# Earlier load of the layer-0 weights, later unpacking of the layer-1 edge list, and new PSUM banks for the layer-0 transposes

A Trainium2 kernel in raw Bass, reviewed for correctness before it was run.

## The reference

~~~python
import numpy as np
import jax
import jax.numpy as jnp
def _softmax(x, axis=-1):
    return jax.nn.softmax(x, axis=axis)
def _gelu(x):
    return jax.nn.gelu(x, approximate=True)
def _silu(x):
    return jax.nn.silu(x)
def _sigmoid(x):
    return jax.nn.sigmoid(x)
def _layernorm(x, axis=-1, eps=1e-05):
    m = jnp.mean(x, axis=axis, keepdims=True)
    v = jnp.var(x, axis=axis, keepdims=True)
    return (x - m) / jnp.sqrt(v + eps)
def _scatter_add(tgt, idx, src, axis=0):
    return tgt.at[idx].add(src)
def _segment_sum(src, seg, n):
    return jax.ops.segment_sum(src, seg, n)
kernel_name = 'mk_gnn_resnorm_d2_gnn_r8_466ef2'
def setup_inputs(seed: int=0):
    np.random.seed(seed)
    _w = jnp.asarray
    def _rec_inputs():
        import jax
        import jax.numpy as jnp
        _gk = jax.random.key(seed)
        x = -0.0002117 + 1 * jax.random.normal(jax.random.fold_in(_gk, 1), (6250, 512), jnp.float32)
        _s = jax.random.randint(jax.random.fold_in(_gk, 2), (50000,), 0, 6250, jnp.int32)
        _d = jax.random.randint(jax.random.fold_in(_gk, 3), (50000,), 0, 6250, jnp.int32)
        _loop = jnp.arange(6250, dtype=jnp.int32)
        src = jnp.concatenate([_s, _d, _loop])
        dst = jnp.concatenate([_d, _s, _loop])
        _o = jnp.argsort(dst, stable=True)
        src = src[_o]
        dst = dst[_o]
        return (x, src, dst)
    x, src, dst = _rec_inputs()
    def _L0_gnn_setup():
        import jax, jax.numpy as jnp
        import numpy as np
        N_NODES = 6250
        key = jax.random.key(seed)
        ks = jax.random.split(key, 5)
        d_in, d_out = (512, 512)
        n_edges = 100000
        x = jax.random.normal(ks[0], (N_NODES, d_in), dtype=jnp.float32)
        edge_index = jax.random.randint(ks[1], (2, n_edges), 0, N_NODES, dtype=jnp.int64)
        s = 1.0 / np.sqrt(d_in)
        W_l = jax.random.uniform(ks[2], (d_out, d_in), dtype=jnp.float32, minval=-s, maxval=s)
        b_l = jax.random.uniform(ks[3], (d_out,), dtype=jnp.float32, minval=-s, maxval=s)
        W_r = jax.random.uniform(ks[4], (d_out, d_in), dtype=jnp.float32, minval=-s, maxval=s)
        return {'x': x, 'edge_index': edge_index, 'W_l': W_l, 'b_l': b_l, 'W_r': W_r}
    _L0_gnn_all = _L0_gnn_setup()
    _L0_gnn_in = {k: v for k, v in _L0_gnn_all.items() if k in ('W_l', 'b_l', 'W_r')}
    del _L0_gnn_all
    def _L1_gnn_setup():
        import jax, jax.numpy as jnp
        import numpy as np
        N_NODES = 1250
        N_EDGES = 20000
        DIM = 512
        LN_EPS = 1e-05
        key = jax.random.key(seed)
        ks = jax.random.split(key, 6)
        scale = 1.0 / np.sqrt(DIM)
        h = jax.random.normal(ks[0], (N_NODES, DIM), dtype=jnp.float32)
        edge_index = jax.random.randint(ks[1], (2, N_EDGES), 0, N_NODES, dtype=jnp.int32)
        W_self = jax.random.normal(ks[2], (DIM, DIM), dtype=jnp.float32) * scale
        b_self = jnp.zeros((DIM,), dtype=jnp.float32)
        W_neigh = jax.random.normal(ks[3], (DIM, DIM), dtype=jnp.float32) * scale
        b_neigh = jnp.zeros((DIM,), dtype=jnp.float32)
        ln_gamma = jnp.ones((DIM,), dtype=jnp.float32)
        ln_beta = jnp.zeros((DIM,), dtype=jnp.float32)
        return {'h': h, 'edge_index': edge_index, 'W_self': W_self, 'b_self': b_self, 'W_neigh': W_neigh, 'b_neigh': b_neigh, 'ln_gamma': ln_gamma, 'ln_beta': ln_beta}
    _L1_gnn_all = _L1_gnn_setup()
    _L1_gnn_in = {k: v for k, v in _L1_gnn_all.items() if k in ('W_self', 'b_self', 'W_neigh', 'b_neigh', 'ln_gamma', 'ln_beta')}
    del _L1_gnn_all
    return {'x': x, 'src': src, 'dst': dst, 'L0_gnn_W_l': _L0_gnn_in['W_l'], 'L0_gnn_b_l': _L0_gnn_in['b_l'], 'L0_gnn_W_r': _L0_gnn_in['W_r'], 'L1_gnn_W_self': _L1_gnn_in['W_self'], 'L1_gnn_b_self': _L1_gnn_in['b_self'], 'L1_gnn_W_neigh': _L1_gnn_in['W_neigh'], 'L1_gnn_b_neigh': _L1_gnn_in['b_neigh'], 'L1_gnn_ln_gamma': _L1_gnn_in['ln_gamma'], 'L1_gnn_ln_beta': _L1_gnn_in['ln_beta']}
def reference(x, src, dst, L0_gnn_W_l, L0_gnn_b_l, L0_gnn_W_r, L1_gnn_W_self, L1_gnn_b_self, L1_gnn_W_neigh, L1_gnn_b_neigh, L1_gnn_ln_gamma, L1_gnn_ln_beta):
    import jax
    import jax.numpy as jnp
    def _L0_gnn_ref(x, edge_index, W_l, b_l, W_r):
        import jax, jax.numpy as jnp
        import numpy as np
        N_NODES = 6250
        x_l = x @ W_l.T + b_l
        src, dst = (edge_index[0], edge_index[1])
        agg = jax.ops.segment_sum(x_l[src], dst, num_segments=N_NODES)
        deg = jax.ops.segment_sum(jnp.ones_like(src, dtype=x.dtype), dst, num_segments=N_NODES)
        out_l = agg / jnp.maximum(deg, 1.0)[:, None]
        out_r = x @ W_r.T
        return out_l + out_r
    def _L1_gnn_ref(h, edge_index, W_self, b_self, W_neigh, b_neigh, ln_gamma, ln_beta):
        import jax, jax.numpy as jnp
        import numpy as np
        N_NODES = 1250
        N_EDGES = 20000
        DIM = 512
        LN_EPS = 1e-05
        n = h.shape[0]
        src = edge_index[0]
        dst = edge_index[1]
        msg = h[dst] @ W_neigh.T + b_neigh
        neigh = jax.ops.segment_sum(msg, src, num_segments=n)
        deg = jax.ops.segment_sum(jnp.ones(src.shape, h.dtype), src, num_segments=n)
        deg = jnp.maximum(deg, 1.0)
        neigh = neigh / deg[:, None]
        out = jax.nn.relu(h @ W_self.T + b_self + neigh)
        x = h + out
        mean = jnp.mean(x, axis=-1, keepdims=True)
        var = jnp.mean(jnp.square(x - mean), axis=-1, keepdims=True)
        return (x - mean) * jax.lax.rsqrt(var + LN_EPS) * ln_gamma + ln_beta
    edge_index = jnp.stack([src, dst])
    x = _layernorm(x + _L0_gnn_ref(x, edge_index, L0_gnn_W_l, L0_gnn_b_l, L0_gnn_W_r), axis=-1)
    x = _layernorm(x + _L1_gnn_ref(x, edge_index, L1_gnn_W_self, L1_gnn_b_self, L1_gnn_W_neigh, L1_gnn_b_neigh, L1_gnn_ln_gamma, L1_gnn_ln_beta), axis=-1)
    return x
_drawn_inputs = setup_inputs
def setup_inputs(seed=0):
    import zlib
    import numpy as np
    out = dict(_drawn_inputs(seed))
    spreads = {'L1_gnn_b_self': (0.0, 0.268),
     'L1_gnn_b_neigh': (0.0, 0.27),
     'L1_gnn_ln_gamma': (1.0, 0.2),
     'L1_gnn_ln_beta': (0.0, 0.1)}
    factors = {}
    for name, (base, spread) in spreads.items():
        noise = np.random.default_rng([zlib.crc32(name.encode()), seed]).standard_normal(out[name].shape)
        drawn = base * np.exp(spread * noise) if base else spread * noise
        out[name] = jnp.asarray(drawn.astype(out[name].dtype))
    for name, factor in factors.items():
        out[name] = (out[name] * factor).astype(out[name].dtype)
    return out
~~~

## The kernel before

This version passed the check below.

Parts that the change does not touch are left out, as marked.

~~~python
import concourse.bass as bass
from concourse import mybir
from contextlib import ExitStack
P = 128
def gnn_two_layers(nc, x, src, dst, w_l_t, b_l, w_r_t, w_self_t, b_self, w_neigh_t, b_neigh, gamma, beta, out):
    f32, f16, bf16, i32 = mybir.dt.float32, mybir.dt.float16, mybir.dt.bfloat16, mybir.dt.int32
    ALU, ACT, AX = mybir.AluOpType, mybir.ActivationFunctionType, mybir.AxisListType
    ds = bass.ds
    N, D = x.shape
    E = src.shape[0]
    T = -(-N // P)
    LAST = N - (T - 1) * P
    KC = D // P
    U = 16
    H = U // 2
    EC = -(-(-(-E // P)) // U) * U
    EFULL, EREST = E // EC, E - E // EC * EC
    GROUP = (2, 1)
    GROUPS = [-(-(-(-E // (P * g)) + T - 1) * g // U) * U // g for g in GROUP]
    assert all((E + T * (P * g - 1)) // (P * g) <= n for n, g in zip(GROUPS, GROUP))
    CHUNKS = [n * g for n, g in zip(GROUPS, GROUP)]
    WIN = P * GROUP[0]
    NWIN = -(-E // WIN)
    WB = 4
    WP = NWIN // WB
    WREST = E - (NWIN - 1) * WIN
    assert WB * WP == NWIN and GROUPS[0] <= 512 and NWIN + T - 1 <= GROUPS[0]
    CW = max(CHUNKS)
    EPS = 1e-5
    GB = 8
    SB = 8
    PB = 4
    TW = 2 * D + 4
    XS = 14
    HS = 10
    assert D ** 0.5 * 2 ** HS < 65504
    BATCH = 7
    NOWHERE = 8191
# ... lines 39 to 41 left out
    with ctx:
        def sb(name, shape, dt):
            return ctx.enter_context(nc.sbuf_tensor(name, shape, dt))
        def sem(name):
            return ctx.enter_context(nc.semaphore(name))
# ... lines 47 to 85 left out
        MB = PB
        RB = (3, 2)
        ACT_CLEARS = 4
        RANKING = CHUNKS[0] // U - EC // U
        RIDE = U // GROUP[0]
        AHEAD = T - RANKING * RIDE
        assert 1 <= AHEAD <= MB
        HC = EC // 2
        MARK = 2.0 ** 18
# ... lines 95 to 112 left out
        HB = 4
        PAIR = [0, 1, 2] * 5 + [1]
# ... lines 115 to 127 left out
        PICK = 2 * KC * D // P
        vec = [where[:, :, :].bitcast(f32).rearrange("p a c -> p (a c)")[:, k * D:(k + 1) * D] for k in range(3)]
        vec += [edges[:, :, :].bitcast(f32).rearrange("p a c -> p (a c)")[:, k * D:(k + 1) * D] for k in range(2)]
        OB = 4
# ... lines 132 to 135 left out
        res_tab = rows[:, 6:8, :]
        mean_nb = flat[:, 0:2 * D].rearrange("p (b d) -> p b d", b=2)
        t_nb = flat[:, 2 * D:4 * D].rearrange("p (b d) -> p b d", b=2)
        t_own = flat[:, 4 * D:6 * D].rearrange("p (b d) -> p b d", b=2)
        r, y = flat[:, 6 * D:7 * D], flat[:, 7 * D:8 * D]
        hin, uout, h_t = (flat[:, k * D:(k + 1) * D] for k in (8, 7, 0))
        part_t = [flat[:, 0:D], flat[:, D:2 * D], w_b[:, 2, :], w_b[:, 3, :]]
        junk = [a[:, :, :].rearrange("p a c -> p (a c)").bitcast(bf16) for a in (put1, put2)]
        rr = [flat[:, 2 * D:3 * D], spot[:, :, :].rearrange("p a c -> p (a c)").bitcast(f32)]
        yy = [flat[:, 3 * D:4 * D], flat[:, 4 * D:5 * D], apart[:, :, :].rearrange("p a c -> p (a c)").bitcast(f32),
              onehot[:, :, :].rearrange("p a c -> p (a c)").bitcast(f32)]
        hb = flat[:, 5 * D:9 * D].rearrange("p (b d) -> p b d", b=OB)
        hbout = flat[:, 2 * D:3 * D]
        assert 9 * D <= 6 * EC
        bias_of = w_b[:, 0, :], w_b[:, 1, :]
        u_in = [a[:, 0:D] if a.dtype == f32 else a[:, 0:D].bitcast(f32) for a in (g_loc[0], g_idx[0], g_loc[1], g_idx[1])]
        sum_a, nm_a, sq_a, sd_a, rs_a = (sb(f"{n}_a", [P, OB], f32) for n in ("sum", "nm", "sq", "sd", "rs"))
        sum_b, nm_b, sq_b, sd_b, rs_b, nb_b = (sb(f"{n}_b", [P, OB], f32) for n in ("sum", "nm", "sq", "sd", "rs", "nb"))
# ... lines 154 to 157 left out
        ps = ctx.enter_context(nc.psum_tensor("ps", [P, 8, 512], f32))
        tables = [nc.dram_tensor(f"table{l}", [T * P, TW], f16, kind="Internal").ap() for l in range(2)]
        h_dram = nc.dram_tensor("h_scratch", [T * P, D], f32, kind="Internal").ap()
        u_dram = nc.dram_tensor("u_scratch", [T * P, D], f32, kind="Internal").ap()
        hb_dram = nc.dram_tensor("hb_scratch", [T * P, D], f32, kind="Internal").ap()
# ... lines 163 to 169 left out
        s_const = sem("s_const")
        s_w = sem("s_w")
        v = sem("v")
        s_scale = sem("s_scale")
# ... lines 174 to 187 left out
        v_gen = sem("v_gen")
        lists = {0: {}, 1: {}}
        for l in range(2):
            for name in ("mask", "used", "max", "cs", "cscol", "cscp", "past", "starts", "tile", "spot", "where", "put", "placed",
                         "list"):
                lists[l][name] = sem(f"s_{name}{l}")
        s_idx = sem("s_idx")
        s_ring = sem("s_ring")
# ... lines 196 to 203 left out
        s_tr = sem("s_tr")
        s_tc = sem("s_tc")
        s_proj = sem("s_proj")
        s_var = sem("s_var")
# ... lines 208 to 242 left out
        XG = 12
# ... lines 244 to 249 left out
        def stored(layer, t, k):
            n = (t - k) // 2 + 1
            return 32 * n if layer == 0 else 32 * slot_tiles(2, k) + 16 * n
        def loaded(layer, t, k):
            return 16 * (layer * slot_tiles(OB, k) + (t - k) // OB + 1)
# ... lines 255 to 266 left out
        def _(sp):
# ... lines 268 to 274 left out
                for p0, p1 in ((0, 96), (96, WP - 1)):
                    sp.dma_start(win_i[a][p0:p1, WB - 1, :],
                                 given[(WB - 1) * n + p0 * WIN:(WB - 1) * n + p1 * WIN].rearrange(
                                     "(p j) -> p j", j=WIN)).then_inc(s_wins, 16)
                sp.dma_start(win_i[a][WP - 1:WP, WB - 1, 0:WREST],
                             given[(NWIN - 1) * WIN:E].rearrange("(p j) -> p j", p=1)).then_inc(s_wins, 16)
            for k in range(4):
                sp.dma_start(acc[:, k * XG:(k + 1) * XG, 0:D],
                             x[k * XG * P:(k + 1) * XG * P, :].rearrange("(t p) d -> p t d", p=P)).then_inc(s_x[k], 16)
            sp.dma_start(acc[0:LAST, T - 1, 0:D], x[(T - 1) * P:N, :]).then_inc(s_x[4], 16)
            with sp.Fori(0, T // BATCH) as i:
                for k in range(BATCH):
                    sp.wait_ge(s_high, BATCH * i + k + 1)
                    sp.wait_ge(s_low, BATCH * i + k + 1)
                    sp.wait_ge(s_tail, BATCH * i + k + 1)
                    sp.dma_start(tables[0][ds((BATCH * i + k) * P, P), :], rows[:, k, :]).then_inc(s_tab[k], 16)
            for layer in range(2):
                wa, wb = ((w_l_t, w_r_t), (w_neigh_t, w_self_t))[layer]
                if layer:
                    sp.wait_ge(s_proj, T)
                else:
                    sp.wait_ge(lists[1]["placed"], EC)
                    for n, a in enumerate((b_l, b_self, b_neigh, gamma, beta)):
                        sp.dma_start(vec[n], a.rearrange("(o d) -> o d", o=1).to_broadcast([P, D])).then_inc(s_vec, 16)
                sp.dma_start(w_a[:], wa.rearrange("(k p) n -> p k n", p=P)).then_inc(s_w, 16)
                sp.dma_start(w_b[:], wb.rearrange("(k p) n -> p k n", p=P)).then_inc(s_w, 16)
                source = (x, h_dram)[layer]
                target = (h_dram, out)[layer]
                def load(t, k, n=P):
                    sp.dma_start(own[0:n, k, :], source[ds(t * P, n), :] if not isinstance(t, int)
                                 else source[t * P:t * P + n, :]).then_inc(s_own[k], 16)
                    if layer == 1:
                        sp.dma_start(u_in[k], u_dram[ds(t * P, P), :] if not isinstance(t, int)
                                     else u_dram[t * P:t * P + P, :]).then_inc(s_uin[k], 16)
                        sp.dma_start(hb[:, k, :], hb_dram[ds(t * P, P), :] if not isinstance(t, int)
                                     else hb_dram[t * P:t * P + P, :]).then_inc(s_hbin[k], 16)
                def tile(t, k):
                    rows_of = (lambda a: a[t * P:t * P + n, :]) if isinstance(t, int) else (lambda a: a[ds(t * P, n), :])
                    if layer == 0:
                        n = P
                        sp.wait_ge(s_res, t + 1)
                        sp.dma_start(rows_of(target), res[:, k % 2, :]).then_inc(s_st[k % 2], 16)
                        sp.dma_start(rows_of(tables[1]), res_tab[:, k % 2, :]).then_inc(s_st[k % 2], 16)
                    else:
                        n = LAST if isinstance(t, int) and t == T - 1 else P
                        if not isinstance(t, int) or t + OB < T:
                            sp.wait_ge(s_y, t + 1)
# ... lines 322 to 325 left out
                    if not isinstance(t, int) or t + OB < T:
                        last = isinstance(t, int) and t + OB == T - 1
                        load(t + OB, k, LAST if last else P)
                if layer == 1:
                    for k in range(2):
                        sp.wait_ge(s_st[k], stored(0, T - 1 - (T - 1 - k) % 2, k))
                    def side(t):
                        sp.dma_start(hin, h_dram[t * P:t * P + P, :] if isinstance(t, int)
                                     else h_dram[ds(t * P, P), :]).then_inc(s_lin, 16)
                    def side_store(t):
                        sp.wait_ge(s_lev, t + 1)
                        sp.dma_start(u_dram[t * P:t * P + P, :] if isinstance(t, int)
                                     else u_dram[ds(t * P, P), :], uout).then_inc(s_lst, 16)
                    def beta_store(t):
                        sp.wait_ge(s_lhb, t + 1)
                        sp.dma_start(hb_dram[t * P:t * P + P, :] if isinstance(t, int)
                                     else hb_dram[ds(t * P, P), :], hbout).then_inc(s_hst, 16)
                    side(0)
                    with sp.Fori(1, T) as t:
# ... lines 345 to 359 left out
        def _(pool):
# ... lines 361 to 366 left out
            nc.gpsimd.memset(tri[:], 1.0).then_inc(s_sel, 1)
            nc.gpsimd.memset(ident[:], 0.0).then_inc(s_sel, 1)
            nc.gpsimd.memset(ones[:], 1.0).then_inc(s_const, 1)
            nc.gpsimd.memset(zeros[:], 0.0)
# ... lines 371 to 373 left out
            nc.gpsimd.affine_select(out=tri[:], in_=tri[:], compare_op=ALU.is_gt, fill=0.0, base=0,
                                    pattern=[[1, P]], channel_multiplier=-1).then_inc(s_const, 1)
            nc.gpsimd.affine_select(out=ident[:], in_=ident[:], compare_op=ALU.not_equal, fill=1.0, base=0,
                                    pattern=[[1, P]], channel_multiplier=-1).then_inc(s_const, 1)
            pool.wait_ge(s_scale, 1)
# ... lines 379 to 382 left out
            def tails(i, first=False):
                for k in range(BATCH):
                    if not first:
                        pool.wait_ge(s_tab[k], 16 * i)
                    nc.gpsimd.tensor_copy(rows[:, k, 2 * D:2 * D + 4].bitcast(i32),
                                          tail[:, ds(BATCH * i + k, 1), :].rearrange("p o c -> p (o c)").bitcast(i32)).then_inc(s_tail, 1)
            tails(0, first=True)
            with pool.Fori(1, T // BATCH) as i:
                tails(i)
            for layer in range(2):
                if layer == 0:
                    for k in range(BATCH):
                        pool.wait_ge(s_tab[k], 16 * (T // BATCH))
                else:
                    def clear(t, k):
                        pool.wait_ge(s_mean, t + 1)
# ... lines 399 to 403 left out
                def gathers(i, first=False):
                    for k in range(U):
                        if k % H == 0:
                            pool.wait_ge(s_idx, (layer * CHUNKS[0]) // H + 2 * i + k // H + 1)
                        if not (first and k < GB):
                            used = chunk0(layer) + U * i + k - GB + 1
                            if not isinstance(used, int):
                                used = pool.to_reg(used)
                            pool.wait_ge(s_sel, 2)
                            pool.wait_ge(s_mm, used)
                        nc.gpsimd.indirect_dma_start(
                            out=rows[:, k % GB, :], out_offset=None, in_=tables[layer][:, :],
# ... lines 416 to 432 left out
        def _(dve):
            V = nc.vector
# ... lines 435 to 455 left out
            dve.wait_ge(s_const, 4)
            V.scalar_tensor_tensor(tri_mark[:], ident[:], MARK, tri[:], ALU.mult, ALU.add).then_inc(s_mark, 1)
            dve.wait_ge(s_edges, 16 * 9)
            link(V.tensor_tensor(pos[:, 0:EC], edges[:, 1, :], dst_next, ALU.is_gt))
# ... lines 460 to 495 left out
            def make_mask(s, n, b):
                if n >= MB:
                    dve.wait_ge(s["used"], n - MB + 1)
                V.tensor_scalar(mask[n % MB], binf[:], iota_bin[:, b:b + 1], None, ALU.is_equal).then_inc(s["mask"], 1)
            def bin_starts(layer):
                key, other, s = edges[:, 1 - layer, :], edges[:, layer, :], lists[layer]
                g = GROUP[layer]
                link(V.tensor_scalar(inta, key, 7, None, ALU.arith_shift_right))
# ... lines 504 to 511 left out
                for b in range(MB, T):
                    make_mask(s, b, b)
                dve.wait_ge(s["used"], T)
                halves = "p (h c) -> p h c"
                link(V.tensor_copy(count_of.rearrange(halves, h=2), ps[0:T, 6:8, 0:HC]))
# ... lines 517 to 539 left out
            def bin_rank(layer, b):
                s = lists[layer]
                halves = "p (h c) -> p h c"
                dve.wait_ge(s["used"], T + b + 1)
                if b:
                    dve.wait_ge(s["max"], b)
                at = 2 * (b % RB[layer])
                V.tensor_tensor(pos.rearrange(halves, h=2), pos.rearrange(halves, h=2), ps[:, at:at + 2, 0:HC],
                                ALU.max).then_inc(s["max"], 1)
                if b + MB < T:
                    make_mask(s, T + b + MB, b + MB)
            def places(layer):
                dve.wait_ge(lists[layer]["max"], T)
                link(V.tensor_scalar(inta, pos, -MARK, None, ALU.add))
                link(V.tensor_scalar(intb, inta, 7, None, ALU.arith_shift_right))
                link(V.tensor_copy(hi, intb))
                link(V.tensor_scalar(intb, inta, 127, None, ALU.bitwise_and))
                link(V.tensor_copy(lo, intb))
            def unpack(layer):
                s, n = lists[layer], CHUNKS[layer]
                dve.wait_ge(s["placed"], EC)
                halves = "p (h c) -> p h c"
                v2i, v2h = (flat[:, k * 1024:k * 1024 + n].bitcast(i32) for k in (0, 1))
                link(V.tensor_copy(v2i.rearrange(halves, h=2), ps[:, 2:4, 0:n // 2]))
                link(V.tensor_scalar(v2h, v2i, 8, None, ALU.arith_shift_right))
                link(V.scalar_tensor_tensor(g_idx[layer][:].rearrange(halves, h=2), ps[:, 0:2, 0:n // 2], 8.0,
                                            v2h.rearrange(halves, h=2), ALU.mult, ALU.add))
                link(V.tensor_scalar(v2h, v2i, 255, None, ALU.bitwise_and))
                link(V.tensor_scalar(g_loc[layer][:], v2h, -1.0, None, ALU.add))
            dve.wait_ge(s_flag, 3)
            flag = dve.value_load(unsorted[0:1, 0:1], min_val=0, max_val=1)
            with dve.If(flag > 0):
                outer, steps[0], chain[0] = steps[0], 0, v_gen
                bin_starts(0)
                for b in range(T):
                    bin_rank(0, b)
                places(0)
                def bin_column(c, k, first=False):
                    s = lists[0]
                    col = PB * c + k
                    if not first:
                        dve.wait_ge(s["placed"], col - PB + 1)
                    V.tensor_scalar(put1[:, k, :], iota_node[:], lo[:, ds(col, 1)], val1[:, ds(col, 1)],
                                    ALU.is_equal, ALU.mult)
# ... lines 584 to 589 left out
                with dve.Fori(1, EC // PB) as c:
                    for k in range(PB):
                        bin_column(c, k)
                unpack(0)
                steps[0], chain[0] = outer, v
            bin_starts(1)
            dve.wait_ge(s_bound, T - 2 * XG)
            link(V.tensor_scalar(top[:], top[:], 2.0 ** -60, None, ALU.max))
            link(V.tensor_scalar(top[:].bitcast(i32), top[:].bitcast(i32), 0x7F800000, None, ALU.bitwise_and))
            link(V.tensor_scalar(scale[:], top[:], 2.0 ** -XS, None, ALU.mult))
            V.reciprocal(inv[:], scale[:]).then_inc(s_scale, 1)
            dve.wait_ge(s_scale, 1)
            def hand_over(layer, i, half):
                V.tensor_scalar(loc_ring[:, half * H:half * H + H], g_loc[layer][:, ds(i * U + half * H, H)],
                                -1.0 if layer else 1.0, None, ALU.mult)
                V.tensor_copy(idx_ring[:, half * H:half * H + H],
                              g_idx[layer][:, ds(i * U + half * H, H)]).then_inc(s_idx, 1)
# ... lines 607 to 634 left out
            def spots(i, k, first):
                s, col = lists[1], U * i + k
                if k == 0:
                    if not first:
# ... lines 639 to 702 left out
                    if beside is not None and k == 2:
                        add_beta(beside)
                    if side is not None and k == U // 2 - 2:
                        evict(side)
                    if k == H - 1 and not last:
                        dve.wait_ge(s_mm, chunk0(1) + U * i + H)
                        hand_over(1, i + 1, 0)
                    add_chunk(i, k)
                if last:
                    add_chunk(i, U - 1)
            for layer in range(2):
                iters = CHUNKS[layer] // U
                if layer == 0:
                    dve.wait_ge(s_zero, 7)
                    for i in range(RANKING):
                        chunks(0, i, first=(i == 0), rank=True)
                    places(1)
                    chunks(0, RANKING, place=0)
                    with dve.Fori(1, EC // U - 1) as c:
                        chunks(0, c + RANKING, place=c)
                    chunks(0, iters - 1, last=True, place=EC // U - 1)
                    unpack(1)
                else:
                    dve.wait_ge(s_hot, CHUNKS[0])
                    hand_over(1, 0, 0)
                    dve.wait_ge(s_zero, 7 + T)
                    adds(0, first=True, beside=0)
                    adds(1, side=0, beside=1)
                    with dve.Fori(2, T) as i:
                        adds(i, side=i - 1, beside=i)
                    adds(T, side=T - 1)
                    with dve.Fori(T + 1, iters - 1) as i:
                        adds(i)
                    adds(iters - 1, last=True)
                dve.wait_ge(s_acc, group0(layer) + GROUPS[layer])
                link(V.tensor_scalar(rdeg[:], acc[:, :, D], 1.0, None, ALU.max))
                link(V.tensor_scalar(has[:], acc[:, :, D], 1.0, None, ALU.min))
                V.reciprocal(rdeg[:], rdeg[:]).then_inc(s_deg, 1)
                if layer == 0:
                    dve.wait_ge(s_vec, 16 * 5)
                    for k in range(2):
                        V.memset(res_tab[:, k, 2 * D:2 * D + 2].bitcast(f32), 2.0 ** -HS)
                        V.memset(res_tab[:, k, 2 * D + 2:2 * D + 4].bitcast(bf16), 2.0 ** HS)
                if layer == 1:
                    break
                begun, per = steps[0], 6
                def tile(t, k):
                    steps[0] = begun + t * per
                    part, slot = ps[:, 4 + 2 * (k % 2), :], k % 2
                    dve.wait_ge(s_proj, t + 1)
                    link(V.scalar_tensor_tensor(r, vec[0], has[:, ds(t, 1)], part, ALU.mult, ALU.add))
                    link(V.tensor_tensor(r, r, own[:, k, :], ALU.add))
                    V.bn_stats(st[:], r).then_inc(v, 1)
                    steps[0] += 1
                    now = steps[0] if isinstance(steps[0], int) else dve.to_reg(steps[0])
                    dve.wait_ge(s_edges, 16 * 9)
                    dve.wait_ge(v, now)
                    V.bn_aggr(mv[:], st[:]).then_inc(s_var, 1)
                    dve.wait_ge(s_var, t + 1)
                    dve.wait_ge(s_sd, t + 1)
                    link(V.reciprocal(rs[:], sd[:]))
# ... lines 764 to 775 left out
            def relus(t, k):
# ... lines 777 to 783 left out
                dve.wait_ge(s_own[k], loaded(1, t, k))
                V.scalar_tensor_tensor(x1, x1, 0.0, own[:, k, :], ALU.max, ALU.add, accum_out=sum_a[:, col]).then_inc(s_sum, 1)
                dve.wait_ge(s_sum, t + 1)
                V.tensor_scalar(nm_a[:, col], sum_a[:, col], -1.0 / D, None, ALU.mult).then_inc(s_na, 1)
# ... lines 788 to 819 left out
            factors(T - 1, (T - 1) % OB)
        @block.tensor
        def _(pe):
            def mm(*args, **kw):
                return nc.tensor.matmul(*args, skip_group_check=True, **kw)
            pe.wait_ge(s_const, 4)
            pe.wait_ge(s_flag, 1)
            mm(ps[:, 0, 64:65], ones[:], bad[:], start=True, stop=True).then_inc(s_flag, 1)
            pe.wait_ge(s_wn, 1)
            for b in range(WB):
                last = mm(ps[0:WP, 0, b:WB], (tri if b == 0 else ones)[0:WP, 0:WP], w_n[:, 0:WB - b],
                          start=(b == 0), stop=(b == WB - 1))
            last.then_inc(s_w0, 1)
            pe.wait_ge(s_whot, WB)
            for bank, lhs in ((1, win_t), (2, win_f[0]), (3, win_f[0]), (4, win_f[1]), (5, win_f[1])):
                at = bank % 2 * P if bank > 1 else 0
                for b in range(WB):
                    last = mm(ps[:, bank, 0:GROUPS[0]], lhs[:, b, at:at + P], w_hot[:, b, :],
                              start=(b == 0), stop=(b == WB - 1))
            last.then_inc(s_win, 1)
            def prepare(layer):
                s = lists[layer]
                pe.wait_ge(s_mark, 1)
                pe.wait_ge(s_pick, 2)
                for b in range(T):
                    pe.wait_ge(s["mask"], b + 1)
                    for h in range(2):
                        last = mm(ps[0:T, 6 + h, 0:HC], unit[:, T - 1 - b:2 * T - 1 - b], mask[b % MB][:, h * HC:(h + 1) * HC],
                                  start=(b == 0), stop=(b == T - 1))
                    last.then_inc(s["used"], 1)
                pe.wait_ge(s["cs"], 1)
                mm(ps[0:T, 6, 0:1], tri[0:T, 0:T], nch[:], start=True, stop=True).then_inc(s["cscol"], 1)
# ... lines 852 to 857 left out
                pe.wait_ge(s["starts"], 1)
                for b in range(AHEAD if layer else T):
                    rank_bin(layer, b)
                pe.wait_ge(s["list"], 1)
            def rank_bin(layer, b):
                s, depth = lists[layer], RB[layer]
                pe.wait_ge(s["mask"], T + b + 1)
                if b >= depth:
                    pe.wait_ge(s["max"], b - depth + 1)
                for n in range(3):
                    for h in range(2):
                        cols = slice(h * HC, (h + 1) * HC)
                        bank = ps[:, 2 * (b % depth) + h, 0:HC]
                        if n == 0:
                            mm(bank, tri_mark[:], mask[(T + b) % MB][:, cols], start=True, stop=False)
                        else:
                            last = mm(bank, pick[b // PICK][:, b % PICK, :], (start_hi, start_lo)[n - 1][:, cols],
                                      start=False, stop=(n == 2))
                last.then_inc(s["used"], 1)
            def place(layer, col, k, start=False, stop=False):
                s, half = lists[layer], CHUNKS[layer] // 2
                pe.wait_ge(s["where"], col + 1)
                if layer:
# ... lines 881 to 898 left out
            def side_turn(t):
# ... lines 900 to 902 left out
                for j in range(KC):
                    last = nc.tensor.transpose(ps[:, 0, j * P:(j + 1) * P], hin[:, j * P:(j + 1) * P], ident[:])
                last.then_inc(s_ltr, 1)
            def side_product(t, j):
                if j == 0:
                    pe.wait_ge(s_ltc, t + 1)
                    if not isinstance(t, int):
                        pe.wait_ge(s_lev, t)
                last = mm(ps[:, 1, :], h_t[:, j * P:(j + 1) * P], w_b[:, j, :], start=(j == 0), stop=(j == KC - 1))
                if j == KC - 1:
                    last.then_inc(s_lproj, 1)
# ... lines 914 to 951 left out
            for layer in range(2):
                iters = CHUNKS[layer] // U
                if layer == 0:
# ... lines 955 to 957 left out
                    with pe.Fori(1, EC // U - 1) as c:
                        sums(0, c + RANKING, placing=c)
                    sums(0, iters - 1, placing=EC // U - 1)
                else:
                    pe.wait_ge(s_w, 32 * 2)
                    pe.wait_ge(s_res, T)
                    row_sums(0, first=True, side=0)
                    with pe.Fori(1, T) as i:
                        row_sums(i, side=i)
                    with pe.Fori(T, iters) as i:
                        row_sums(i)
                pe.wait_ge(s_acc, group0(layer) + GROUPS[layer])
                if layer == 1:
                    break
                pe.wait_ge(s_w, 32)
                def turn(t, k):
                    g = layer * T + t
                    pe.wait_ge(s_mean, g + 1)
                    if not (isinstance(g, int) and g == 0):
                        pe.wait_ge(s_tc, g)
                    for j in range(KC):
                        nc.tensor.transpose(ps[:, 0, j * P:(j + 1) * P], mean_nb[:, k % 2, j * P:(j + 1) * P], ident[:])
                    pe.wait_ge(s_own[k % OB], loaded(layer, t, k % OB))
                    for j in range(KC):
                        last = nc.tensor.transpose(ps[:, 1, j * P:(j + 1) * P], own[:, k % OB, j * P:(j + 1) * P], ident[:])
                    last.then_inc(s_tr, 1)
                def tile(t, k):
                    g = layer * T + t
                    if not (isinstance(t, int) and t == T - 1):
                        turn(t + 1, k + 1)
                    pe.wait_ge(s_tc, g + 1)
                    if not (isinstance(g, int) and g < 2):
                        pe.wait_ge(s_res, g - 1)
                    for n, (lhs, w) in enumerate(((t_nb, w_a), (t_own, w_b))):
                        for j in range(KC):
                            last = mm(ps[:, 4 + 2 * (k % 2), :], lhs[:, k % 2, j * P:(j + 1) * P], w[:, j, :],
                                      start=(n == 0 and j == 0), stop=(n == 1 and j == KC - 1))
                    last.then_inc(s_proj, 1)
                turn(0, 0)
                over_tiles(pe, tile)
            def turn_sum(t, k):
                if not (isinstance(t, int) and t < OB):
                    pe.wait_ge(s_ptc, t - OB + 1)
                for j in range(KC):
                    last = nc.tensor.transpose(ps[:, k % OB, j * P:(j + 1) * P],
                                               acc[:, t, j * P:(j + 1) * P], ident[:])
                last.then_inc(s_pt, 1)
            def project(t, k):
# ... lines 1006 to 1010 left out
                for j in range(KC):
                    last = mm(ps[:, 4 + k, :], part_t[k % OB][:, j * P:(j + 1) * P], w_a[:, j, :],
                              start=(j == 0), stop=(j == KC - 1))
                last.then_inc(s_pp, 1)
# ... lines 1015 to 1019 left out
        def _(act):
# ... lines 1021 to 1033 left out
            for k, (b0, b1) in enumerate(((0, PICK), (PICK, T))):
                nc.scalar.activation(pick[k][:, 0:b1 - b0, :], ident[0:T, b0:b1].rearrange("p (b o) -> p b o", o=1)
                                     .to_broadcast([T, b1 - b0, P]), ACT.Copy, scale=2.0).then_inc(s_pick, 1)
            for k in range(2, 5):
                act.wait_ge(s_x[k], 16)
# ... lines 1039 to 1043 left out
            def high(i, first=False):
                for k in range(BATCH):
                    if not first:
                        act.wait_ge(s_tab[k], 16 * i)
                    nc.scalar.activation(rows[:, k, 0:D], acc[:, ds(BATCH * i + k, 1), 0:D].rearrange("p o d -> p (o d)"),
                                         ACT.Copy, scale=inv[:, ds(BATCH * i + k, 1)]).then_inc(s_high, 1)
            def clear(i):
                act.wait_ge(s_low, BATCH * i + BATCH)
                nc.scalar.activation(acc[:, BATCH * i:BATCH * i + BATCH, :] if isinstance(i, int) else acc[:, ds(BATCH * i, BATCH), :],
                                     zeros[:, 0:1].rearrange("p (a b) -> p a b", a=1).to_broadcast([P, BATCH, D + 1]),
                                     ACT.Copy).then_inc(s_zero, 1)
            high(0, first=True)
            with act.Fori(1, T // BATCH) as i:
# ... lines 1057 to 1059 left out
            def puts(c, first=False):
                s = lists[1]
                for k in range(2 * PB):
                    col = 2 * PB * c + k
                    if k % PB == 0:
                        act.wait_ge(s["spot"], col + PB)
                    if not (first and k < PB):
                        act.wait_ge(s["placed"], col - PB + 1)
                    nc.scalar.activation(put1[:, k % PB, :], spot[:, k, :], ACT.Copy, scale=val1[:, ds(col, 1)])
                    nc.scalar.activation(put2[:, k % PB, :], spot[:, k, :], ACT.Copy,
                                         scale=val2[:, ds(col, 1)]).then_inc(s["put"], 1)
            puts(0, first=True)
            with act.Fori(1, EC // (2 * PB)) as c:
                puts(c)
            act.wait_ge(s_deg, 1)
            def mean(t, k):
                if not (isinstance(t, int) and t < 2):
                    act.wait_ge(s_tr, t - 1)
                nc.scalar.activation(mean_nb[:, k % 2, :], acc[:, ds(t, 1), 0:D].rearrange("p o d -> p (o d)"),
                                     ACT.Copy, scale=rdeg[:, ds(t, 1)]).then_inc(s_mean, 1)
            def turned(t, k):
                act.wait_ge(s_tr, t + 1)
                if not (isinstance(t, int) and t < 2):
                    act.wait_ge(s_proj, t - 1)
                nc.scalar.activation(t_nb[:, k % 2, :], ps[:, 0, :], ACT.Copy)
                nc.scalar.activation(t_own[:, k % 2, :], ps[:, 1, :], ACT.Copy).then_inc(s_tc, 1)
            def tile(t, k):
                if not (isinstance(t, int) and t + 2 >= T):
                    mean(t + 2, k)
                if not (isinstance(t, int) and t + 1 >= T):
                    turned(t + 1, k + 1)
                act.wait_ge(s_var, t + 1)
                nc.scalar.activation(sd[:], mv[:, 1:2], ACT.Sqrt, bias=eps[:]).then_inc(s_sd, 1)
            mean(0, 0)
            mean(1, 1)
            turned(0, 0)
            over_tiles(act, tile)
            def side_turned(t):
                act.wait_ge(s_ltr, t + 1)
                if not isinstance(t, int):
                    act.wait_ge(s_lproj, t)
                nc.scalar.activation(h_t, ps[:, 0, :], ACT.Copy).then_inc(s_ltc, 1)
            def hots(i, first=False, side=None):
                for j in range(U // HB):
                    n, at = U * i + HB * j, HB * (j % 2)
                    if j % 2 == 0:
                        act.wait_ge(s_idx, chunk0(1) // H + 2 * i + j // 2 + 1)
# ... lines 1107 to 1124 left out
            def sum_turned(t, k):
                act.wait_ge(s_pt, t + 1)
                if not (isinstance(t, int) and t < OB):
                    act.wait_ge(s_pp, t - OB + 1)
                nc.scalar.activation(part_t[k % OB], ps[:, k % OB, :], ACT.Copy).then_inc(s_ptc, 1)
            def spread_a(t, k):
                col = slice(k, k + 1)
# ... lines 1132 to 1143 left out
            def result(t, k):
                slot, col = k % 2, slice(k, k + 1)
                act.wait_ge(s_nb, t + 1)
                act.wait_ge(s_st[slot], stored(1, t - 2, slot) if not (isinstance(t, int) and t < 2)
                            else stored(0, T - 1 - (T - 1 - slot) % 2, slot))
                nc.scalar.activation(res[:, slot, :], yy[k], ACT.Identity, scale=rs_b[:, col],
                                     bias=nb_b[:, col]).then_inc(s_out, 1)
# ... lines 1151 to 1164 left out
def kernel(x, src, dst, L0_gnn_W_l, L0_gnn_b_l, L0_gnn_W_r, L1_gnn_W_self, L1_gnn_b_self, L1_gnn_W_neigh,
# ... lines 1166 to 1175 left out
    for name, a in given:
        a = np.ascontiguousarray(a)
        arrays[f"in_{name}"] = a
        args.append(nc.dram_tensor(f"in_{name}", a.shape, mybir.dt.from_np(a.dtype), kind="ExternalInput").ap())
    out = nc.dram_tensor("out_0", arrays["in_x"].shape, mybir.dt.float32, kind="ExternalOutput").ap()
# ... lines 1181 to 1184 left out
~~~

## The change

The change shortens the gap between the end of layer 0's aggregation and its projection. The two weight matrices are fetched while edges are still being aggregated, instead of after the layer-1 list has been placed. Unpacking of that list moves behind the degree reciprocals, so ScalarE and TensorE can start on means and transposes while VectorE unpacks. To allow the overlap, unpacking takes scratch columns from `6 * D` on, and the transposes use PSUM banks 5 and 7 so that banks 0 to 3 keep the list.

~~~diff
--- before.py
+++ after.py
@@ -292,13 +292,15 @@
                 wa, wb = ((w_l_t, w_r_t), (w_neigh_t, w_self_t))[layer]
                 if layer:
                     sp.wait_ge(s_proj, T)
                 else:
+                    sp.wait_ge(lists[1]["used"], T)
+                sp.dma_start(w_a[:], wa.rearrange("(k p) n -> p k n", p=P)).then_inc(s_w, 16)
+                sp.dma_start(w_b[:], wb.rearrange("(k p) n -> p k n", p=P)).then_inc(s_w, 16)
+                if layer == 0:
                     sp.wait_ge(lists[1]["placed"], EC)
                     for n, a in enumerate((b_l, b_self, b_neigh, gamma, beta)):
                         sp.dma_start(vec[n], a.rearrange("(o d) -> o d", o=1).to_broadcast([P, D])).then_inc(s_vec, 16)
-                sp.dma_start(w_a[:], wa.rearrange("(k p) n -> p k n", p=P)).then_inc(s_w, 16)
-                sp.dma_start(w_b[:], wb.rearrange("(k p) n -> p k n", p=P)).then_inc(s_w, 16)
                 source = (x, h_dram)[layer]
                 target = (h_dram, out)[layer]
                 def load(t, k, n=P):
                     sp.dma_start(own[0:n, k, :], source[ds(t * P, n), :] if not isinstance(t, int)
@@ -558,9 +560,9 @@
             def unpack(layer):
                 s, n = lists[layer], CHUNKS[layer]
                 dve.wait_ge(s["placed"], EC)
                 halves = "p (h c) -> p h c"
-                v2i, v2h = (flat[:, k * 1024:k * 1024 + n].bitcast(i32) for k in (0, 1))
+                v2i, v2h = (flat[:, k:k + n].bitcast(i32) for k in ((6 * D, 6 * D + n) if layer else (0, 1024)))
                 link(V.tensor_copy(v2i.rearrange(halves, h=2), ps[:, 2:4, 0:n // 2]))
                 link(V.tensor_scalar(v2h, v2i, 8, None, ALU.arith_shift_right))
                 link(V.scalar_tensor_tensor(g_idx[layer][:].rearrange(halves, h=2), ps[:, 0:2, 0:n // 2], 8.0,
                                             v2h.rearrange(halves, h=2), ALU.mult, ALU.add))
@@ -720,9 +722,8 @@
                     chunks(0, RANKING, place=0)
                     with dve.Fori(1, EC // U - 1) as c:
                         chunks(0, c + RANKING, place=c)
                     chunks(0, iters - 1, last=True, place=EC // U - 1)
-                    unpack(1)
                 else:
                     dve.wait_ge(s_hot, CHUNKS[0])
                     hand_over(1, 0, 0)
                     dve.wait_ge(s_zero, 7 + T)
@@ -738,8 +739,9 @@
                 link(V.tensor_scalar(rdeg[:], acc[:, :, D], 1.0, None, ALU.max))
                 link(V.tensor_scalar(has[:], acc[:, :, D], 1.0, None, ALU.min))
                 V.reciprocal(rdeg[:], rdeg[:]).then_inc(s_deg, 1)
                 if layer == 0:
+                    unpack(1)
                     dve.wait_ge(s_vec, 16 * 5)
                     for k in range(2):
                         V.memset(res_tab[:, k, 2 * D:2 * D + 2].bitcast(f32), 2.0 ** -HS)
                         V.memset(res_tab[:, k, 2 * D + 2:2 * D + 4].bitcast(bf16), 2.0 ** HS)
@@ -975,12 +977,12 @@
                     pe.wait_ge(s_mean, g + 1)
                     if not (isinstance(g, int) and g == 0):
                         pe.wait_ge(s_tc, g)
                     for j in range(KC):
-                        nc.tensor.transpose(ps[:, 0, j * P:(j + 1) * P], mean_nb[:, k % 2, j * P:(j + 1) * P], ident[:])
+                        nc.tensor.transpose(ps[:, 5, j * P:(j + 1) * P], mean_nb[:, k % 2, j * P:(j + 1) * P], ident[:])
                     pe.wait_ge(s_own[k % OB], loaded(layer, t, k % OB))
                     for j in range(KC):
-                        last = nc.tensor.transpose(ps[:, 1, j * P:(j + 1) * P], own[:, k % OB, j * P:(j + 1) * P], ident[:])
+                        last = nc.tensor.transpose(ps[:, 7, j * P:(j + 1) * P], own[:, k % OB, j * P:(j + 1) * P], ident[:])
                     last.then_inc(s_tr, 1)
                 def tile(t, k):
                     g = layer * T + t
                     if not (isinstance(t, int) and t == T - 1):
@@ -1080,10 +1082,10 @@
             def turned(t, k):
                 act.wait_ge(s_tr, t + 1)
                 if not (isinstance(t, int) and t < 2):
                     act.wait_ge(s_proj, t - 1)
-                nc.scalar.activation(t_nb[:, k % 2, :], ps[:, 0, :], ACT.Copy)
-                nc.scalar.activation(t_own[:, k % 2, :], ps[:, 1, :], ACT.Copy).then_inc(s_tc, 1)
+                nc.scalar.activation(t_nb[:, k % 2, :], ps[:, 5, :], ACT.Copy)
+                nc.scalar.activation(t_own[:, k % 2, :], ps[:, 7, :], ACT.Copy).then_inc(s_tc, 1)
             def tile(t, k):
                 if not (isinstance(t, int) and t + 2 >= T):
                     mean(t + 2, k)
                 if not (isinstance(t, int) and t + 1 >= T):
~~~

## The check

The check is the build for the chip, then a run in the instruction-level simulator with its race detector on. The run must end, and the outputs must be finite and agree with the reference within bounds. The ways it can end:

A. it passes
B. a data race: two accesses to the same memory (SBUF, PSUM or DRAM) that nothing orders, a PSUM bank conflict among them
C. a semaphore race: a wait that different increments can meet, or an increment or clear that is not ordered with a wait and can change what the wait sees
D. deadlock or hang: instructions wait on each other for ever, whether the build finds the cycle, the simulator stops, or the run times out
E. NaN or inf turns up in an output or on the way
F. wrong values: finite, but they differ from the reference by more than the check allows
G. a read of memory that was never written or still holds another tile's data, or an access out of bounds
H. the build refuses the kernel: no space, an operand or instruction that the hardware rules do not allow, or a check of the builder such as low-precision accumulation
I. the chip stops the program with an error

## The review, before the run

Sizes: E = 106250, T = 49, EC = 832, CHUNKS = (928, 880), RANKING = 6, RIDE = 8, AHEAD = 1, PICK = 2·4·512/128 = 32.

**Weight load (least trusted).** SP used to wait for `lists[1]["placed"]` at EC before writing `w_a` and `w_b`. It now waits for `sp.wait_ge(lists[1]["used"], T)`.

`used` is incremented in two passes. The counting loop in `prepare` gives T increments. `rank_bin` gives T more, as `dve.wait_ge(s["used"], T + b + 1)` in `bin_rank` confirms. The value 49 therefore means that counting is over and no ranking is guaranteed. All ranking matmuls are done only at 98.

The wait does not delay SP at all. `bin_starts(1)` itself waits for `used` at T before `s_scale` is raised. The table rows, and so SP's table loop, depend on that scale. When SP arrives the value is already at least 49.

Only `AHEAD` = 1 layer-1 bin is ranked in `prepare`. The other 48 are ranked during the first six layer-0 iterations, bins 2 to 48 after gathers that need the stored tables.

Each ranking matmul reads `pick[b // PICK][:, b % PICK, :]`. The declaration of `pick` is left out, but `PICK = 2 * KC * D // P` is exactly the number of 128-column two-byte blocks in a float32 `[P, KC, D]` buffer. That is the shape of `w_a` and `w_b`, and there are two `pick` pieces, of 32 and 17 bins.

If they are views of the weight buffers, both DMAs write bytes that TensorE still has to read for bins 1 to 48, with nothing ordering them. The old wait covered this, because placing follows ranking. A wait for `2 * T` would cover it too. If `pick` lives elsewhere, the early load is harmless.

**PSUM banks.**
- `unpack(1)` reads `ps[:, 2:4]` and `ps[:, 0:2]` after `placed` reaches EC.
- Transposes now write banks 5 and 7, and projections use 4 and 6 through `4 + 2 * (k % 2)`. No bank is shared with the unpack, which meets the bank-by-quadrant rule of the Trainium skill's PSUM page.
- Earlier sums in banks 4 to 7 are drained: PE waits for `s_acc` at `group0(layer) + GROUPS[layer]` before `turn(0, 0)`.
- Reuse of 5 and 7 is ordered by `s_tr` one way and `pe.wait_ge(s_tc, g)` the other. Both the writer and the ScalarE reader were changed.
- Layer 1 rewrites bank 0 only after `pe.wait_ge(s_res, T)`, which follows the unpack in VectorE order.

**Scratch in `flat`.**
- Layer 1 uses columns 3072:3952 and 3952:4832, within 6·EC = 4992.
- ScalarE's concurrent `mean_nb`, `t_nb` and `t_own` occupy 0:3072.
- `r` and `y` overlap the scratch, but `r` is written later by VectorE and `y` is never used. `hin` is loaded only after `s_proj` reaches T.
- Any list data held there is dead at `placed` = EC: ScalarE's `puts` reach that wait through `put` and `placed`.
- Layer 0's offsets 0 and 1024 are unchanged.

**List consumers.** `hand_over(1, 0, 0)` is the first use of the unpacked list in `g_idx[1]` and `g_loc[1]`, and it still follows `unpack(1)` in VectorE order. `begun = steps[0]` is taken after the unpack, so the `link` count stays consistent.

**Semaphores and progress.** `s_w` still gets 32 per layer against waits of 32 and 64. `s_vec` still gets 80, and the `vec` loads still follow `placed`. `s_deg` moves before the `placed` wait, but PE reaches its placing without needing anything later from VectorE, so no cycle appears.

**Shapes and numerics.** The arithmetic is unchanged. Both scratch slices are `n` wide and 32-bit.

Chances: A 19%, B 72%, C 1%, D 1%, E 1%, F 4%, G 1%, H 1%, I 0%.

Forecast: B.

## The result

The version failed with a data race.

~~~text
RaceCondition: Single-core race (core 0)
WRITE(w_a) without proper synchronization with prior op READ(w_a) which is PE instruction #138, but this WRITE is only synchronized with PE instructions through #132. The current op is SDMA packets on HWDGE queue of SP (qSPDynamicHW) engines 0,1,2,3,4,5,6,7,8,9,10,11,12,13,14,15 (#72 on engine 0).
Prior Instruction I-8149 :  PE Matmult out=[dt.float32@ps_set+1536:[[4096, 128], [1, 416]]] in=[dt.float16@flat_set+1248:[[9984, 49], [1, 416]], dt.float16@w_a_set+128:[[4096, 49], [1, 128]]] start_tensor_calc=False stop_tensor_calc=True tile_size=(64, 128) tile_position=(0, 0)  update:S[s_used1]++1
Current Instruction I-170 :  SP DMACopy wait:S[s_used1]>=49 out=[dt.float32@w_a_set:[[2048, 128], [512, 4], [1, 512]]] in=[dt.float32@in_w_l_t_set:[[512, 128], [65536, 4], [1, 512]]] queue=qSPDynamicHW mode=Copy oob_is_err=True cce_op=AluOpType.bypass single_packet=False ant_dge_precooked=True  update:S[s_w]+=16
~~~

## The repair

A later version passed the same check. Against the failing version:

~~~diff
--- before.py
+++ after.py
@@ -287,19 +287,19 @@
                     sp.wait_ge(s_high, BATCH * i + k + 1)
                     sp.wait_ge(s_low, BATCH * i + k + 1)
                     sp.wait_ge(s_tail, BATCH * i + k + 1)
                     sp.dma_start(tables[0][ds((BATCH * i + k) * P, P), :], rows[:, k, :]).then_inc(s_tab[k], 16)
             for layer in range(2):
                 wa, wb = ((w_l_t, w_r_t), (w_neigh_t, w_self_t))[layer]
                 if layer:
                     sp.wait_ge(s_proj, T)
                 else:
-                    sp.wait_ge(lists[1]["used"], T)
+                    sp.wait_ge(lists[1]["used"], 2 * T)
                 sp.dma_start(w_a[:], wa.rearrange("(k p) n -> p k n", p=P)).then_inc(s_w, 16)
                 sp.dma_start(w_b[:], wb.rearrange("(k p) n -> p k n", p=P)).then_inc(s_w, 16)
                 if layer == 0:
                     sp.wait_ge(lists[1]["placed"], EC)
                     for n, a in enumerate((b_l, b_self, b_neigh, gamma, beta)):
                         sp.dma_start(vec[n], a.rearrange("(o d) -> o d", o=1).to_broadcast([P, D])).then_inc(s_vec, 16)
                 source = (x, h_dram)[layer]
                 target = (h_dram, out)[layer]
                 def load(t, k, n=P):
~~~

## Why

**The fault.** SP writes `w_a` while TensorE still has to read the ranking tables kept in the same bytes. The line is `sp.wait_ge(lists[1]["used"], T)`, followed at once by the DMA into `w_a[:]`.

The tool settles that the two share memory. The matmul's second operand is `dt.float16@w_a_set+128:[[4096, 49], [1, 128]]`. 4096 half-words are 8192 bytes, the same partition row as the 2048 float32 words of the DMA's destination. The DMA covers the whole row on 128 partitions. The matmul reads half-words 128 to 255 on 49 of them.

That operand is `pick[b // PICK][:, b % PICK, :]`. Offset 128 is block 1 of its piece, which is bin 1 in the first piece or bin 33 in the second. The instruction number, #138, speaks for b = 1, since the 33 bins before bin 33 would alone be 198 matmuls. The other fields agree. The output starts at `ps_set+1536`, which is bank 3. With `RB` giving depth 2 for layer 1, `2 * (b % depth) + h` is 3 for b = 1 and h = 1. `stop_tensor_calc=True` marks n = 2, and the instruction carries `S[s_used1]++1`. It is the last of the six matmuls of bin 1.

**The arithmetic.** `s_used1` is incremented in two passes over T = 49 bins. The counting loop in `prepare` raises it to 49 and `rank_bin` raises it to 98. `bin_rank` shows the second range with `dve.wait_ge(s["used"], T + b + 1)`. A wait for 49 therefore proves only that counting is over.

The wait also adds no ordering that SP did not have. Before SP arrives, its table loop has waited for `s_tail`. Those increments follow `pool.wait_ge(s_scale, 1)`, and `s_scale` follows `bin_starts(1)`, which itself waits for `used` at T.

`prepare(1)` ranks AHEAD = 49 − 6·8 = 1 bin. The other 48 are ranked during the six layer-0 iterations of `RANKING`. Bin 1 is the first of those, and it is the one the tool names.

The version before was safe here because both weight loads stood behind `placed` at EC, and placing follows ranking.

**The repair.** It changes one line, to `sp.wait_ge(lists[1]["used"], 2 * T)`. The value 98 comes from the last matmul of the last ranked bin. TensorE completes matmuls in order, so every earlier read of the ranking tables is done. This is a true ordering and not a silenced check. It creates no cycle: the table stores that ranking depends on are issued earlier on SP, and the run passed. The load still goes ahead of the `placed` wait.

The rest of the change is untouched by the repair and passed with it: the later `unpack(1)`, its scratch from `6 * D`, the transposes in banks 5 and 7, and the `vec` loads behind `placed`.

**Not settled.** The tool names only `w_a`. Bins 32 to 48 use the second piece of `pick`. By size that piece fits `w_b`, whose DMA follows the same wait, but no message shows it. The tool gives PE ordering through #132 and the read as #138. The gap of six equals one bin's matmuls. Which semaphore carried the order as far as #132 cannot be read from the printed lines. The run stopped at the race, so it shows no wrong values.

## On a chip

It would very likely do harm on a chip, though no chip run is shown: the DMA can put float32 weights over float16 ranking tables that bins still unranked have to read, so edge positions and then the layer-1 list would be wrong. This rests on the code and on the Trainium skill's page "Trainium Architecture — The Big Picture", which calls unsynchronised concurrent access to one memory a real hazard.

## The review in hindsight

The review was right and named the cause. The deciding step was counting both passes over the semaphore: "The value 49 therefore means that counting is over and no ranking is guaranteed. All ranking matmuls are done only at 98." It then asked what ranking still reads, and inferred from `PICK = 2 * KC * D // P` that `pick` has the size of the weight buffers. The tool's `w_a_set+128` confirmed that inference for `w_a`. The wait it proposed, `2 * T`, is the line of the repair.

It left 19% on a pass because the declaration of `pick` was left out above, and that reserve was fair.

One statement is too broad: "Each ranking matmul reads `pick[b // PICK][:, b % PICK, :]`". The matmuls with n = 0 read `tri_mark`, so four of a bin's six read `pick`. The conclusion does not depend on it.

## What to carry to other kernels

When a load is moved earlier onto a buffer that has another use, list every reader and writer of those bytes under every name. Size constants can betray an alias, as `PICK` does here. Then count what the new wait's value proves: a semaphore that several passes share reaches T long before its last pass ends. If the engine already depended on that value before the wait, the wait orders nothing new.
